# A change to a kernel

A Trainium2 kernel in raw Bass for eight cores. Each change is traced through the code before it is run; then its result is given, and at the end why.

## The inputs

From the reference program:

~~~python
kernel_name = 'mk_prb_d1_jaxref_2048_a9c745'
~~~

The reference program's inputs, by name, type and shape, before any split over the cores:

~~~text
L0_attn_x: float32 [2, 8192, 2048]
L0_attn_Wq: float32 [2048, 2048]
L0_attn_bq: float32 [2048]
L0_attn_Wk: float32 [2048, 512]
L0_attn_bk: float32 [512]
L0_attn_Wv: float32 [2048, 512]
L0_attn_bv: float32 [512]
L0_attn_Wo: float32 [2048, 2048]
L0_attn_bo: float32 [2048]
L0_ffn_wq_gate: int32 [5632, 2048]
L0_ffn_s_gate: float32 [5632]
L0_ffn_wq_up: int32 [5632, 2048]
L0_ffn_s_up: float32 [5632]
L0_ffn_wq_down: int32 [2048, 5632]
L0_ffn_s_down: float32 [2048]
~~~

## The kernel

This version passes the check below. Parts that the changes do not touch are left out, as marked.

~~~python
import collections
import contextlib
import math
import numpy as np
import concourse.bass as bass
import concourse.mybir as mybir
from concourse.bass_utils import run_bass_kernel_spmd
F32 = mybir.dt.float32
BF16 = mybir.dt.bfloat16
U8 = mybir.dt.uint8
AF = mybir.ActivationFunctionType
ALU = mybir.AluOpType
AX = mybir.AxisListType
T = 8192
D = 2048
OWN = 2048
NCH = 16
NHT = 44
NSLOT = 5
EXPS = 1.0 / math.sqrt(128.0)
LN_EPS = 1e-5
UNITS = [(s, h) for s in range(4) for h in range(16)]
PAIRS = [(u, p) for u, (s, _) in enumerate(UNITS) for p in range(8 * (s + 1))]
PAIR_NO = {up: i for i, up in enumerate(PAIRS)}
RING = [(s, g, j) for s in range(4) for g in range(4) for j in range(s + 1)]
RING_NO = {c: n for n, c in enumerate(RING)}
JOB_MM = {"T": 8, "K": 16, "V": 16, "KN": 4, "CK": 1, "Q": 16, "QN": 4, "CQ": 1, "AT": 4, "WO": 16}
JOB_COST = {"T": 2.5, "K": 16, "V": 16, "KN": 4, "CK": 1, "Q": 16, "QN": 4, "CQ": 1, "AT": 1.2, "WO": 16}
# ... lines 29 to 75 left out
def schedule():
# ... lines 77 to 79 left out
    at = [0]
    pending = collections.deque()
    done = set()
    def small(job):
        seq.append(("J", job, 0, JOB_MM[job[0]]))
        done.add(job)
        return JOB_COST[job[0]]
# ... lines 87 to 93 left out
        m0 = at[0]
        m1 = min(16, m0 + max(1, n), inside[0][0] if inside else 16)
        seq.append(("J", job, m0, m1))
        at[0] = m1
# ... lines 98 to 102 left out
    def flush(job, i):
        while job not in done:
            step_job(16, i)
    def left_to(mark):
        total = 0.0
        for n, (job, inside) in enumerate(bg):
            total += (16 - (at[0] if n == 0 else 0)) * cost[job]
            total += sum(JOB_COST[j[0]] for _, j in inside)
            if job == mark:
                return total
        return 0.0
    def blocked(units_done):
        if not bg:
            return True
        job = bg[0][0]
        return job[0] == "Q" and job[1] > 0 and (job[1] - 1) * 16 + job[2] >= units_done
# ... lines 119 to 126 left out
    for i, (u, p) in enumerate(PAIRS):
# ... lines 128 to 132 left out
        per = max(0.0, left_to(marker[s]) - extra * (15 - h)) / steps
# ... lines 134 to 140 left out
        if i + 2 < len(PAIRS):
            s2, h2 = UNITS[PAIRS[i + 2][0]]
            if PAIRS[i + 2][1] == 0 and h2 % 4 == 0:
                flush(("CQ", s2, h2 // 4), i)
            seq.append(("S", i + 2))
        seq.append(("AV", i))
        if p == npairs - 1:
            units_done += 1
            pending.append((i + 3, u))
    while bg:
        step_job(16, len(PAIRS) + 9)
    seq.append(("F",))
    while pending:
        small(("AT", pending.popleft()[1], 0))
    for o in range(16):
        seq.append(("J", ("WO", o, 3), 0, 16))
    return seq
SEQ = schedule()
JOB_NO = {}
JOB_BANK = {}
BANK_JOBS = ([], [])
_bank, _open = 0, False
for _it in SEQ:
    if _it[0] != "J":
        continue
    _job, _m0, _m1 = _it[1:]
    if JOB_MM[_job[0]] == 16:
        if _m0 == 0:
            _bank = 1 - _bank
        _open = _m1 < 16
    if _m0 == 0:
        if JOB_MM[_job[0]] == 16:
            _b = _bank
        elif _open:
# ... lines 175 to 178 left out
        JOB_BANK[_job] = (_b, len(BANK_JOBS[_b]))
        BANK_JOBS[_b].append(_job)
SEQ_END = {it[1]: x for x, it in enumerate(SEQ) if it[0] == "J" and it[3] == JOB_MM[it[1][0]]}
SEQ_AV = {it[1]: x for x, it in enumerate(SEQ) if it[0] == "AV"}
WO_LIST = [j for j in JOB_NO if j[0] == "WO"]
WO_NO = {j: n for n, j in enumerate(WO_LIST)}
ROPE_LIST = [j for j in sorted(SEQ_END, key=SEQ_END.get) if j[0] in ("K", "Q")]
ROPE_NO = {j: n for n, j in enumerate(ROPE_LIST)}
WOW_NO = {(o, 0): o for o in range(16)}
WOW_NO.update({(o, 1): 16 + o for o in range(16)})
def wow_buf(k):
    if k < 16:
        return k % 2, k // 2
    b = (k - 14) % 4
    return b, (k - 16) // 4
def ring_last_pair(n):
    s, g, j = RING[n]
    return PAIR_NO[(16 * s + 4 * g + 3, 8 * j + 7)]
def ring_trigger():
    at = {}
    for n, (s, g, j) in enumerate(RING):
        x = SEQ_END[("K", 4 * j + 3, 3)]
        if n >= NSLOT:
            x = max(x, SEQ_AV[ring_last_pair(n - NSLOT)])
        at.setdefault(x, []).append(n)
    return at
RING_AT = ring_trigger()
def build_program():
    nc = bass.Bass("TRN2", target_bir_lowering=False)
    x_in = nc.dram_tensor("x_perm", [T, D], F32, kind="ExternalInput").ap()
    x_own = nc.dram_tensor("x_ownT", [16, 128, OWN], F32, kind="ExternalInput").ap()
    wq = nc.dram_tensor("wq_t", [128, 16, 2048], F32, kind="ExternalInput").ap()
    wk = nc.dram_tensor("wk_t", [128, 8192], F32, kind="ExternalInput").ap()
    wv = nc.dram_tensor("wv_t", [128, 8192], F32, kind="ExternalInput").ap()
    wo = nc.dram_tensor("wo_t", [128, 16, 2048], F32, kind="ExternalInput").ap()
    cst_in = nc.dram_tensor("cst", [128, 148], F32, kind="ExternalInput").ap()
    wg_d = nc.dram_tensor("wg8", [128, 44, 2048], U8, kind="ExternalInput").ap()
    wu_d = nc.dram_tensor("wu8", [128, 44, 2048], U8, kind="ExternalInput").ap()
    wd_d = nc.dram_tensor("wd8", [128, 16, 44 * 128], U8, kind="ExternalInput").ap()
    ktab_in = nc.dram_tensor("ktab", [16, 128, 1024], F32, kind="ExternalInput").ap()
    qtab_in = nc.dram_tensor("qtab", [4, 128, 1024], F32, kind="ExternalInput").ap()
    idm_in = nc.dram_tensor("idm", [128, 256], F32, kind="ExternalInput").ap()
    out = nc.dram_tensor("out", [16, 128, OWN], F32, kind="ExternalOutput").ap()
    kt_scr = nc.dram_tensor("kt_scr", [4, 128, T], BF16, kind="Internal").ap()
    v_scr = nc.dram_tensor("v_scr", [4, 128, 64, 129], BF16, kind="Internal").ap()
    xo_scr = nc.dram_tensor("xo_scr", [16, 128, OWN], BF16, kind="Internal").ap()
    ft_scr = nc.dram_tensor("ft_scr", [16, 128, OWN], BF16, kind="Internal").ap()
    acc_scr = nc.dram_tensor("acc_scr", [16, 128, OWN], F32, kind="Internal").ap()
    wq_scr = nc.dram_tensor("wq_scr", [128, 16, 2048], BF16, kind="Internal").ap()
    wo_scr = nc.dram_tensor("wo_scr", [128, 16, 2048], BF16, kind="Internal").ap()
    xo_pv = xo_scr.rearrange("a p c -> p a c")
    ft_pv = ft_scr.rearrange("a p c -> p a c")
    def at(name, off, shape, dt):
        return nc.alloc_sbuf_tensor_at(name, shape, dt, offset=off).ap()
    top = [16896]
    def take(name, shape, dt):
        size = int(np.prod(shape[1:])) * {F32: 4, BF16: 2, U8: 1}[dt]
        ap = at(name, top[0], shape, dt)
        top[0] += (size + 31) & ~31
        return ap
    R1 = top[0]
    wkb = take("wkb", [128, 8192], BF16)
# ... lines 241 to 245 left out
    R2 = top[0]
    xoT = take("xoT", [128, 16, 512], BF16)
    wqb = [take(f"wqb{i}", [128, 2048], BF16) for i in range(2)]
    xnb = [take(f"xnb{i}", [128, D], BF16) for i in range(2)]
    R3 = top[0]
    kring = [take(f"kring{i}", [128, 2048], BF16) for i in range(NSLOT)]
    vring = [take(f"vring{i}", [128, 16, 129], BF16) for i in range(NSLOT)]
    qt = take("qt", [128, 16 * 512], BF16)
    ptb = [take(f"ptb{i}", [128, 2, 512], BF16) for i in range(4)]
# ... lines 255 to 262 left out
    R3_END = top[0]
    assert R2 - R1 == 90112 and R3 - R2 == 32768
    QT = R3 + NSLOT * (4096 + 4128)
    cst = take("cst_s", [128, 148], F32)
# ... lines 267 to 285 left out
    lnv = take("lnv", [128, 1], F32)
    eps_c = take("eps_c", [128, 1], F32)
    cb_c = take("cb_c", [128, 1], F32)
    ccol = take("ccol", [128, 16], F32)
    assert top[0] <= 229376, top[0]
    xe = [at(f"xe{i}", R3 + 8192 * i, [128, D], F32) for i in range(4)]
    idm_f = at("idm_f", R3 + 32768, [128, 256], F32)
    WST = [QT, QT + 8192, QT + 16384, R2, R2 + 8192, R2 + 16384, QT, QT + 8192]
    wst = [at(f"wst{i}", WST[i], [128, 2048], F32) for i in range(8)]
    xbuf = [xb[0], xb[1]] + xe + [xb[j % 2] for j in range(6, 64)]
    feat = [at(f"feat{i}", R1 + 16384 * i, [128, 16, 512], BF16) for i in range(4)]
    ost = [at(f"ost{i}", R1 + 65536 + 2048 * i, [128, 512], F32) for i in range(3)]
    WOB = [R1 + 71680, R1 + 75776, R3, R3 + 4096 * NSLOT]
    wob = [at(f"wob{i}", WOB[i], [128, 2048], BF16) for i in range(4)]
    xt = [at(f"xt{i}", R1 + 81920 + 2048 * i, [128, 512], F32) for i in range(3)]
    gu = at("gu", R1, [128, NHT, 1024], BF16)
    xnf = at("xnf", R2, [128, 16, 1024], BF16)
    FW = [QT, R3 + 4096]
    wg8 = [at(f"wg8_{i}", FW[i], [128, 2048], U8) for i in range(2)]
    wu8 = [at(f"wu8_{i}", FW[i] + 2048, [128, 2048], U8) for i in range(2)]
    wgb = [at(f"wgb{i}", FW[i] + 4096, [128, 2048], BF16) for i in range(2)]
    wub = [at(f"wub{i}", FW[i] + 8192, [128, 2048], BF16) for i in range(2)]
    fgo = [at(f"fgo{i}", R3 + 24608 + 2048 * i, [128, 512], F32) for i in range(4)]
    wd8 = [at("wd8_0", R3 + 32800, [128, 44 * 128], U8), at("wd8_1", R3 + 16384, [128, 44 * 128], U8)]
    wdb = [at(f"wdb{i}", QT + 12288 + 11264 * i, [128, 44 * 128], BF16) for i in range(2)]
    acc = [at(f"acc{i}", R3 + 2048 * i, [128, 512], F32) for i in range(2)]
    dst = [at("dst0", R3 + 22016, [128, 512], F32), at("dst1", R3 + 38432, [128, 512], F32)]
    assert R3 + 40480 <= QT and QT + 12288 + 2 * 11264 <= R3_END
    P = nc.alloc_psum_tensor("P", [128, 4096], F32).ap()
    BK = [P[:, 512 * i: 512 * (i + 1)] for i in range(8)]
    BKH = [b.bitcast(BF16) for b in BK]
    SB = [P[:, 1024 * i: 1024 * (i + 1)].rearrange("p (t c) -> p t c", t=2) for i in range(2)]
    AVQ = P[:, 2048:2048 + 684].rearrange("p (a c) -> p a c", a=4)
    with contextlib.ExitStack() as stack:
        def sem(name):
            return stack.enter_context(nc.semaphore(name))
        s_id = sem("ident_ld")
        s_const = sem("const_ld")
        s_prep = sem("const_ready")
        s_vones = sem("v_ones")
        s_wst = [sem(f"wkv_ld{i}") for i in range(6)]
        s_wkv = sem("wkv_cast")
        s_x_ld = [sem(f"x_ld{i}") for i in range(2)]
        s_xe_ld = [sem(f"xe_ld{i}") for i in range(4)]
        s_ktab = sem("ktab_ld")
        s_qtab = sem("qtab_ld")
        s_wq_ld = [sem(f"wq_ld{i}") for i in range(2)]
        s_wqb_ld = [sem(f"wq_bf_ld{i}") for i in range(2)]
        s_wob_ld = [sem(f"wo_bf_ld{i}") for i in range(4)]
        s_wqst = [sem(f"wq_st{i}") for i in range(2)]
        s_wost = [sem(f"wo_st{i}") for i in range(2)]
        s_ring = [sem(f"ring_ld{i}") for i in range(NSLOT)]
        s_var = sem("variance")
        s_lnv = sem("ln_variance")
        s_rstd = sem("rstd")
        s_xn = sem("xn")
        s_seq = sem("vector_order")
        s_bgmm = [sem(f"bg_mm{i}") for i in range(2)]
        s_bgev = [sem(f"bg_free{i}") for i in range(2)]
        s_rope = sem("roped")
        s_ksq = sem("k_squares")
        s_qsq = sem("q_squares")
# ... lines 348 to 352 left out
        s_cc = sem("c_ready")
        s_own = sem("own_copied")
        s_kst = [sem(f"k_st{i}") for i in range(2)]
        s_vst = [sem(f"v_st{i}") for i in range(2)]
        s_vst0 = [sem(f"v_st_first{i}") for i in range(2)]
        s_xost = sem("own_st")
        s_s = sem("scores")
        s_p = sem("p_ready")
        s_m = sem("p_masked")
        s_av = sem("av_pair")
        s_att = sem("att_ready")
        s_fst = [sem(f"feat_st{i}") for i in range(2)]
        s_feat = [sem(f"feat_ld{i}") for i in range(3)]
        s_wo_ld = [sem(f"wo_ld{i}") for i in range(2)]
        s_xt = [sem(f"xt_ld{i}") for i in range(3)]
        s_ost = [sem(f"acc_st{i}") for i in range(3)]
# ... lines 369 to 383 left out
        def bank_of(job):
            return 6 + JOB_BANK[job][0]
        def job_done(e, job):
            b, k = JOB_BANK[job]
            e.wait_ge(s_bgmm[b], k + 1)
        def roped(e, *job):
            e.wait_ge(s_rope, ROPE_NO[job] + 1)
        def job_evicted(e, *jobs):
            for b in range(2):
                n = max([JOB_BANK[j][1] + 1 for j in jobs if JOB_BANK[j][0] == b], default=0)
                if n:
                    e.wait_ge(s_bgev[b], n)
        def store_v(e, a, b):
            job_evicted(e, ("V", a, b))
            e.dma_start(out=v_scr[:, :, 4 * a + b, :].rearrange("g p c -> p g c"),
                        in_=vst[b % 2][:, :, :]).then_inc((s_vst if a else s_vst0)[b % 2], 16)
        def v_buffer_free(e, a, b):
            n = 4 * a + b
            if 2 <= n < 6:
                e.wait_ge(s_vst0[b % 2], 16 * (n // 2))
            elif n >= 6:
                e.wait_ge(s_vst[b % 2], 16 * ((n - 4) // 2))
        def x_loaded(e, j):
            if 2 <= j < 6:
                e.wait_ge(s_xe_ld[j - 2], 16)
            else:
                e.wait_ge(s_x_ld[j % 2], 16 if j < 2 else 16 * ((j - 6) // 2 + 2))
        def kv_stored(e, g, r):
            e.wait_ge(s_kst[g % 2], 16 * (2 * r + g // 2 + 1))
            for i in range(2):
                e.wait_ge(s_vst0[i], 32)
                if r:
                    e.wait_ge(s_vst[i], 32 * r)
        def on_scalar(job):
            return (job[0] == "V" and job[1] < 4) or (job[0] == "T" and job[1] < 16 and job[2] == 1)
        LAST_JOBS = sorted(JOB_NO, key=JOB_NO.get)[-2:]
        NPAIR = len(PAIRS)
        EARLY = PAIR_NO[(59, 31)]
        def sync_program(e):
            def load_wo(k):
                b, o = wow_buf(k)[0], k % 16
                e.wait_ge(s_wost[o % 2], 16 * (o // 2 + 1))
                e.dma_start(out=wob[b][:], in_=wo_scr[:, o]).then_inc(s_wob_ld[b], 16)
            def store_out(m, tc):
                c0 = m // 16 * 1024 + tc * 512
                e.wait_ge(s_dev, 2 * m + tc + 1)
                e.dma_start(out=out[m % 16][:, c0:c0 + 512], in_=dst[tc][:]
                            ).then_inc(s_out[tc], 16)
            e.dma_start(out=xb[0][:], in_=x_in[0:128, :]).then_inc(s_x_ld[0], 16)
            e.dma_start(out=idm_f[:], in_=idm_in[:, :]).then_inc(s_id, 16)
            def load_wkv(i):
                src = wv if i < 4 else wk
                e.dma_start(out=wst[i][:], in_=src[:, 2048 * (i % 4):2048 * (i % 4 + 1)]
                            ).then_inc(s_wst[i % 6], 16)
            def load_x(j):
                e.dma_start(out=xbuf[j][:], in_=x_in[128 * j:128 * (j + 1), :]).then_inc(
                    s_xe_ld[j - 2] if 2 <= j < 6 else s_x_ld[j % 2], 16)
# ... lines 441 to 453 left out
            for j in range(6, 8):
                e.wait_ge(s_xn, j - 5)
                load_x(j)
            e.dma_start(out=qtab[:], in_=qtab_in[0]).then_inc(s_qtab, 16)
            for x, it in enumerate(SEQ):
                if it[0] == "J":
                    job, m0, m1 = it[1:]
                    kind, a, b = job
                    if m1 == JOB_MM["T"] and kind == "T" and b == 0 and 8 <= a + 3 < 64:
                        e.wait_ge(s_xn, a + 2)
                        e.dma_start(out=xb[(a + 1) % 2][:],
                                    in_=x_in[(a + 3) * 128:(a + 4) * 128, :]
                                    ).then_inc(s_x_ld[(a + 1) % 2], 16)
                    if m0 == 0 and kind == "Q" and a == 0:
                        e.wait_ge(s_wq_ld[b % 2], 16 * (b // 2 + 1))
                        e.dma_start(out=wq_scr[:, b], in_=wqb[b % 2][:]).then_inc(s_wqst[b % 2], 16)
                    if m0 == 0 and kind == "WO" and b == 0:
                        e.wait_ge(s_wo_ld[a % 2], 16 * (a // 2 + 1))
                        e.dma_start(out=wo_scr[:, a], in_=wob[a % 2][:]).then_inc(s_wost[a % 2], 16)
                    if m0 == 0 and kind == "WO":
                        w = WO_NO[job]
                        for v in range(3) if w == 0 else [w + 2] if w + 2 < 64 else []:
                            if v >= 3:
                                job_evicted(e, WO_LIST[v - 3])
                            elif v == 2:
                                roped(e, "Q", 3, 15)
                            else:
                                roped(e, "K", 15, 3)
                            o, st = WO_LIST[v][1:]
                            e.dma_start(out=xt[v % 3][:], in_=x_own[o][:, st * 512:(st + 1) * 512]
                                        ).then_inc(s_xt[v % 3], 16)
                    if m1 == JOB_MM[kind] and kind == "Q" and 16 <= 16 * a + b + 2 < 64:
                        n = 16 * a + b + 2
                        e.wait_ge(s_wqst[n % 2], 128)
                        job_done(e, job)
                        e.dma_start(out=wqb[n % 2][:], in_=wq_scr[:, n % 16]
                                    ).then_inc(s_wqb_ld[n % 2], 16)
                    if m1 == JOB_MM[kind] and kind == "WO" and (b == 3 or (b == 2 and a >= 14)):
                        k = a + (20 if b == 3 else 4)
                        if k < 32:
                            job_done(e, job)
                            load_wo(k)
                    if m1 == JOB_MM[kind]:
                        if kind == "K":
                            n = 4 * a + b
                            roped(e, "K", a, b)
                            e.dma_start(out=kt_scr[b][:, a * 512:(a + 1) * 512],
                                        in_=ktst[n % 2][:]).then_inc(s_kst[n % 2], 16)
                            if b == 3 and a + 1 < NCH:
                                e.dma_start(out=ktab[:], in_=ktab_in[a + 1]).then_inc(s_ktab, 16)
                        elif kind == "V":
                            if a:
                                store_v(e, a, b)
                        elif kind == "KN" and a % 4 == 3:
                            s = a // 4
                            roped(e, "K", a, 3)
                            e.wait_ge(s_own, a + 1)
                            e.dma_start(out=xo_pv[:, :, s * 512:(s + 1) * 512],
                                        in_=xoT[:, :, :]).then_inc(s_xost, 16)
                            if s == 3:
                                for i in range(2):
                                    e.wait_ge(s_fst[0], 128 * (i + 1))
                                    e.wait_ge(s_fst[1], 128 * (i + 1))
                                    e.dma_start(out=feat[i][:, :, :],
                                                in_=ft_pv[:, :, i * 512:(i + 1) * 512]
                                                ).then_inc(s_feat[i], 16)
                        elif kind == "Q" and b == 15:
                            if a < 3:
                                roped(e, "Q", a, 15)
                                e.dma_start(out=qtab[:], in_=qtab_in[a + 1]).then_inc(s_qtab, 16)
                            else:
                                job_done(e, job)
                                e.wait_ge(s_xost, 64)
                                e.dma_start(out=xnf[:, :, :], in_=xo_pv[:, :, 0:1024]
                                            ).then_inc(s_xnf, 16)
                        elif kind == "AT" and a < 48:
                            job_evicted(e, job)
                            s, h = UNITS[a]
                            e.dma_start(out=ft_scr[h][:, s * 512:(s + 1) * 512],
                                        in_=fstg[a % 2][:]).then_inc(s_fst[a % 2], 16)
                            if a == 47:
                                e.wait_ge(s_fst[0], 384)
                                e.wait_ge(s_fst[1], 384)
                                job_done(e, ("K", 15, 3))
                                e.dma_start(out=feat[2][:, :, :], in_=ft_pv[:, :, 1024:1536]
                                            ).then_inc(s_feat[2], 16)
                        elif kind == "WO":
                            w = WO_NO[job]
                            job_evicted(e, job)
                            e.dma_start(out=acc_scr[a][:, b * 512:(b + 1) * 512],
                                        in_=ost[w % 3][:]).then_inc(s_ost[w % 3], 16)
                if it == ("AV", EARLY):
                    e.wait_ge(s_av, EARLY + 1)
                    load_wo(16)
# ... lines 548 to 551 left out
                    e.wait_ge(s_av, NPAIR)
                    e.dma_start(out=wg8[1][:], in_=wg_d[:, 1]).then_inc(s_g_ld[1], 16)
                    e.dma_start(out=wu8[1][:], in_=wu_d[:, 1]).then_inc(s_u_ld[1], 16)
                for n in RING_AT.get(x, ()):
                    s, g, j = RING[n]
                    if n >= NSLOT:
                        e.wait_ge(s_av, ring_last_pair(n - NSLOT) + 1)
                    else:
                        e.wait_ge(s_prep, 2)
                    kv_stored(e, g, 4 * j + 3)
                    e.dma_start(out=kring[n % NSLOT][:],
                                in_=kt_scr[g][:, j * 2048:(j + 1) * 2048]
                                ).then_inc(s_ring[n % NSLOT], 16)
                    e.dma_start(out=vring[n % NSLOT][:, :, :],
                                in_=v_scr[g][:, 16 * j:16 * j + 16, :]
                                ).then_inc(s_ring[n % NSLOT], 16)
            for F in range(2):
                if F:
                    e.wait_ge(s_u, 88)
                    e.dma_start(out=xnf[:, :, :], in_=xo_pv[:, :, 1024:2048]
                                ).then_inc(s_xnf, 16)
                for ht in range(NHT):
# ... lines 574 to 600 left out
            e.wait_ge(s_out[1], 512)
        def gpsimd_program(e):
            for i in range(2):
                e.memset(vst[i][:, :, 128:129], 1.0).then_inc(s_vones, 1)
            masked = 0
            def load_wo(k):
                b = wow_buf(k)[0]
                e.dma_start(out=wob[b][:], in_=wo[:, k % 16]).then_inc(s_wo_ld[b], 16)
            for x, it in enumerate(SEQ):
                if it[0] == "S":
                    i = it[1]
                    u, p = PAIRS[i]
                    s, h = UNITS[u]
                    em = 2 * p - 16 * s
                    if em >= 0:
                        if em % 4 == 2:
                            if i >= 4:
                                e.wait_ge(s_av, i - 3)
                            e.memset(ptb[i % 4][:, :, 128 * (em // 4):32 * em], 0.0)
                        e.wait_ge(s_p, i + 1)
                        if masked == 0:
                            e.wait_ge(s_prep, 2)
                        masked += 1
                        e.tensor_tensor(out=ptb[i % 4][:, :, 32 * em:32 * em + 64],
                                        in0=ptb[i % 4][:, :, 32 * em:32 * em + 64],
                                        in1=maskb[:, :, :], op=ALU.mult).then_inc(s_m, 1)
                elif it[0] == "J" and it[3] == JOB_MM[it[1][0]]:
                    kind, a, b = it[1]
                    if kind == "V" and a == 0:
                        store_v(e, a, b)
                    elif kind == "K" and b == 3:
                        if a == 0:
                            e.wait_ge(s_wkv, 8)
                            e.dma_start(out=wqb[0][:], in_=wq[:, 0]).then_inc(s_wq_ld[0], 16)
                            e.dma_start(out=wqb[1][:], in_=wq[:, 1]).then_inc(s_wq_ld[1], 16)
                        job_evicted(e, *[("T", 4 * a + t, hf) for t in range(4) for hf in range(2)])
                        if a % 4 == 0 and a:
                            job_done(e, ("Q", a // 4 - 1, 15))
                            e.wait_ge(s_xost, 16 * (a // 4))
                        e.tensor_copy(
                            out=xoT[:, :, (a % 4) * 128:(a % 4 + 1) * 128].rearrange(
                                "p a (t c) -> p a t c", t=4),
                            in_=xnT[a % 2].rearrange("p a (t c) -> p a t c", t=4)[:, :, :, 0:32]
                        ).then_inc(s_own, 1)
                    elif kind == "Q":
                        q = 16 * a + b
                        if q + 2 < 16:
                            job_done(e, it[1])
                            e.wait_ge(s_wqst[q % 2], 16 * (q // 2 + 1))
                            e.dma_start(out=wqb[q % 2][:], in_=wq[:, q + 2]
                                        ).then_inc(s_wq_ld[q % 2], 16)
                        if q == 48:
                            e.wait_ge(s_xn, 64)
                            load_wo(0)
                            load_wo(1)
                    elif kind == "CQ":
                        e.wait_ge(s_crt, 4 * a + b + 1)
                        if a:
                            e.wait_ge(s_p, PAIR_NO[(16 * (a - 1) + 4 * b + 3, 8 * a - 1)] + 1)
                        e.tensor_scalar(out=ccol[:, 4 * b:4 * b + 4], in0=croot[:], scalar1=-1.0,
                                        scalar2=None, op0=ALU.mult).then_inc(s_cc, 1)
                    elif kind == "WO" and b == 2 and a + 2 < 16:
                        job_done(e, it[1])
                        e.wait_ge(s_wost[a % 2], 16 * (a // 2 + 1))
                        load_wo(a + 2)
        def vector_program(e):
            count = [0]
            def mark(ins):
                count[0] += 1
                ins.then_inc(s_seq, 1)
            def settle(e):
                e.wait_ge(s_seq, count[0])
# ... lines 673 to 680 left out
            def ln_stats(j):
                i = j % 2
                x_loaded(e, j)
                for k in range(4):
                    st = e.bn_stats(out=stats[i][:, k, :], in_=xbuf[j][:, 512 * k:512 * (k + 1)])
                mark(st)
                settle(e)
                e.bn_aggr(out=mv[i][:], in_=stats[i].rearrange("p a c -> p (a c)")
                          ).then_inc(s_var, 1)
            def ln_norm(j):
                i = j % 2
                e.wait_ge(s_rstd, j + 1)
                if j >= 2:
                    job_done(e, ("T", j - 2, 1))
                e.tensor_scalar(out=xnb[i][:], in0=xbuf[j][:], scalar1=mv[i][:, 0:1],
                                scalar2=rstd[i][:], op0=ALU.subtract,
                                op1=ALU.mult).then_inc(s_xn, 1)
            def cast_gate_up(n):
                pp = n % 2
                e.wait_ge(s_g_ld[pp], 16 * (n // 2 + 1))
                if n >= 2:
                    e.wait_ge(s_u, 2 * (n - 1))
                e.tensor_scalar(out=wgb[pp][:], in0=wg8[pp][:], scalar1=-128.0, scalar2=None,
                                op0=ALU.add).then_inc(s_gc, 1)
                e.wait_ge(s_u_ld[pp], 16 * (n // 2 + 1))
                e.tensor_scalar(out=wub[pp][:], in0=wu8[pp][:], scalar1=-128.0, scalar2=None,
                                op0=ALU.add).then_inc(s_uc, 1)
            def cast_down(m):
                e.wait_ge(s_d_ld[m % 2], 16 * (m // 2 + 1))
                if m >= 2:
                    e.wait_ge(s_dm, 2 * (m - 1))
                e.tensor_scalar(out=wdb[m % 2][:], in0=wd8[m % 2][:], scalar1=-128.0,
                                scalar2=None, op0=ALU.add).then_inc(s_dc, 1)
# ... lines 714 to 756 left out
            for x, it in enumerate(SEQ):
# ... lines 758 to 785 left out
                if kind == "T":
                    j, r = a, a // 4
                    if not on_scalar(job):
                        if r >= 2 and j % 4 == 0 and b == 0:
                            job_done(e, ("K", r - 2, 3))
                            e.wait_ge(s_own, r - 1)
                        job_done(e, job)
                        e.tensor_copy(out=xnT[r % 2][:, 8 * b:8 * b + 8,
# ... lines 794 to 848 left out
                elif kind == "AT":
# ... lines 850 to 853 left out
                    if a >= 48:
                        if a == 48:
                            job_done(e, ("K", 15, 3))
                            e.wait_ge(s_own, 16)
                        dest = feat[3][:, a - 48, :]
                    else:
                        if a >= 2:
                            e.wait_ge(s_fst[a % 2], 16 * (a // 2))
                        dest = fstg[a % 2][:]
                    e.tensor_scalar(out=dest, in0=BKH[bank][:, 0:512], scalar1=bvs[:, g:g + 1],
# ... lines 864 to 909 left out
        def scalar_program(e):
            def root(j):
                e.wait_ge(s_var, j + 1)
                e.activation(out=lnv[:], in_=mv[j % 2][:, 1:2], func=AF.Ln, bias=eps_c[:]
                             ).then_inc(s_lnv, 1)
                e.wait_ge(s_lnv, j + 1)
                e.activation(out=rstd[j % 2][:], in_=lnv[:], func=AF.Exp, scale=-0.5
                             ).then_inc(s_rstd, 1)
            def cast_wkv(i):
                e.wait_ge(s_wst[i % 6], 16 * (i // 6 + 1))
                dest = wvb if i < 4 else wkb
                e.activation(out=dest[:, 2048 * (i % 4):2048 * (i % 4 + 1)], in_=wst[i][:],
                             func=AF.Identity).then_inc(s_wkv, 1)
            root(0)
            cast_wkv(0)
            for x, it in enumerate(SEQ):
# ... lines 926 to 949 left out
                elif it[0] == "J" and it[3] == JOB_MM[it[1][0]]:
# ... lines 951 to 963 left out
                    elif kind == "T" and on_scalar(job):
                        r = a // 4
                        if r >= 2 and a % 4 == 0:
                            job_done(e, ("K", r - 2, 3))
                            e.wait_ge(s_own, r - 1)
                        job_done(e, job)
                        e.activation(out=xnT[r % 2][:, 8 * b:8 * b + 8,
# ... lines 971 to 997 left out
        def tensor_program(e):
# ... lines 999 to 1028 left out
            for x, it in enumerate(SEQ):
                if it[0] == "S":
# ... lines 1031 to 1037 left out
                    if p % 8 == 0 and h % 4 == 0:
                        e.wait_ge(s_ring[n % NSLOT], 32 * (n // NSLOT + 1))
                    if i >= 2:
                        e.wait_ge(s_p, i - 1)
                    for t in range(2):
                        kt = (2 * p + t) % 16
                        mm = e.matmul(out=SB[i % 2][:, t, c0:512],
                                      lhsT=kring[n % NSLOT][:, kt * 128:(kt + 1) * 128],
                                      rhs=qt[:, h * 512 + c0:(h + 1) * 512], start=True, stop=True)
                    mm.then_inc(s_s, 1)
                elif it[0] == "AV":
                    i = it[1]
                    u, p = PAIRS[i]
                    s, h = UNITS[u]
                    em = 2 * p - 16 * s
                    n = RING_NO[(s, h // 4, p // 8)]
                    if p == 0 and u:
                        e.wait_ge(s_att, u)
# ... lines 1056 to 1060 left out
                    for t in range(2):
                        kt = (2 * p + t) % 16
                        for qi in range(max(em, 0) // 4, 4):
                            mm = e.matmul(out=AVQ[:, qi, 0:129],
                                          lhsT=ptb[i % 4][:, t, qi * 128:(qi + 1) * 128],
                                          rhs=vring[n % NSLOT][:, kt, :],
                                          start=(p == 0 and t == 0 and qi in (0, 3)),
                                          stop=(em + t == 4 * qi + 3), skip_group_check=True)
# ... lines 1069 to 1072 left out
                else:
                    job, m0, m1 = it[1:]
                    kind, a, b = job
                    bank = bank_of(job)
                    which, k = JOB_BANK[job]
                    if m0 == 0 and k:
                        job_evicted(e, BANK_JOBS[which][k - 1])
                    if m0 == 0:
                        if kind == "T" and b == 0:
                            e.wait_ge(s_xn, a + 1)
                        elif kind == "V":
                            job_evicted(e, ("T", 4 * a + b, 0), ("T", 4 * a + b, 1))
                        elif kind == "K" and b == 0:
                            job_evicted(e, *[("T", 4 * a + t, hf)
                                             for t in range(4) for hf in range(2)])
                        elif kind == "KN":
                            e.wait_ge(s_ksq, 4 * (a + 1))
                        elif kind == "CK":
                            e.wait_ge(s_dgk, 4 * a + 4)
                        elif kind == "Q":
                            q = 16 * a + b
                            if a == 0:
                                e.wait_ge(s_wq_ld[b % 2], 16 * (b // 2 + 1))
                            else:
                                e.wait_ge(s_wqb_ld[b % 2], 16 * ((q - 16) // 2 + 1))
                            if b == 0:
                                e.wait_ge(s_own, 4 * (a + 1))
                        elif kind == "QN":
                            e.wait_ge(s_qsq, 16 * a + 4 * b + 4)
                        elif kind == "CQ":
                            e.wait_ge(s_dgq, 4 * a + b + 1)
                        elif kind == "AT":
                            e.wait_ge(s_att, a + 1)
                        elif kind == "WO":
                            wb, use = wow_buf(WOW_NO[(a, 0 if b < 3 else 1)])
                            if b < 3:
                                e.wait_ge(s_wo_ld[wb], 16 * (use + 1))
                            else:
                                e.wait_ge(s_wob_ld[wb], 16 * (use + 1))
                            if a == 0 and b < 3:
                                e.wait_ge(s_feat[b], 16)
                            if a == 0 and b == 3:
                                job_evicted(e, *[("AT", u, 0) for u in range(48, 64)])
                    for m in range(m0, m1):
                        first, last = m == 0, m == JOB_MM[kind] - 1
                        if kind == "T":
                            dt = 8 * b + m
# ... lines 1120 to 1127 left out
                        elif kind == "V":
                            if a == 0 and m % 4 == 0:
                                e.wait_ge(s_wkv, 1 + m // 4)
                            mm = e.matmul(out=BK[bank], lhsT=xnT[a % 2][:, m, b * 128:(b + 1) * 128],
                                          rhs=wvb[:, 512 * m:512 * (m + 1)], start=first, stop=last)
                        elif kind in ("KN", "QN"):
                            mm = e.matmul(out=P[0:4, 512 * bank:512 * (bank + 1)],
                                          lhsT=onehot[:, m, :], rhs=sqb[m][:],
                                          start=first, stop=last)
                        elif kind == "CK":
                            mm = e.matmul(out=BK[bank][:, 0:4], lhsT=ones4[:], rhs=dgk[:],
                                          start=True, stop=True)
                        elif kind == "CQ":
                            mm = e.matmul(out=BK[bank][:, 0:4], lhsT=ones4[:], rhs=dgq[:],
                                          start=True, stop=True)
                        elif kind == "Q":
                            mm = e.matmul(out=BK[bank],
                                          lhsT=wqb[b % 2][:, m * 128:(m + 1) * 128],
                                          rhs=xoT[:, m, :], start=first, stop=last)
                        elif kind == "AT":
                            mm = e.transpose(out=BKH[bank][:, m * 128:(m + 1) * 128],
                                             in_=attb[a % 2][:, m * 128:(m + 1) * 128],
                                             identity=ident_bf[:])
                        else:
                            wb = wow_buf(WOW_NO[(a, 0 if b < 3 else 1)])[0]
                            mm = e.matmul(out=BK[bank],
                                          lhsT=wob[wb][:, m * 128:(m + 1) * 128],
                                          rhs=feat[b][:, m, :], start=first, stop=last)
                    if m1 == JOB_MM[kind]:
                        mm.then_inc(s_bgmm[which], 1)
            for F in range(2):
# ... lines 1159 to 1185 left out
        blk.tensor(tensor_program)
    return nc
_ROPE_BASE = 1000000.0
def _rope_tables(positions):
    inv = 1.0 / _ROPE_BASE ** (np.arange(0, 64, dtype=np.float64) * 2.0 / 128.0)
    ang = inv[:, None] * np.asarray(positions, dtype=np.float64)[None, :]
    cos, sin = np.cos(ang), np.sin(ang)
    return np.concatenate([np.concatenate([cos, cos], axis=0),
                           np.concatenate([sin, -sin], axis=0)], axis=1).astype(np.float32)
def host_inmaps(L0_attn_x, L0_attn_Wq, L0_attn_bq, L0_attn_Wk, L0_attn_bk,
# ... lines 1196 to 1198 left out
    x = np.asarray(L0_attn_x, dtype=np.float32)
    wq = np.asarray(L0_attn_Wq, dtype=np.float32)
    wk = np.asarray(L0_attn_Wk, dtype=np.float32)
    wv = np.asarray(L0_attn_Wv, dtype=np.float32)
# ... lines 1203 to 1213 left out
    def tiled(w):
        return np.ascontiguousarray(
            w.reshape(16, 128, 16, 128).transpose(1, 2, 0, 3)).reshape(128, 16, 2048)
# ... lines 1217 to 1250 left out
def kernel(**inputs):
    in_maps = host_inmaps(**inputs)
    nc = build_program()
    res = run_bass_kernel_spmd(nc, in_maps, core_ids=list(range(8)))
    full = np.empty((2, T, D), dtype=np.float32)
    for cid in range(8):
        b, c = cid // 4, cid % 4
        full[b, c::4] = np.asarray(res.results[cid]["out"]).reshape(D, OWN).T
    return full
# ... lines 1260 to 1263 left out
~~~

## The check

Each version is built for the chip and then run in the instruction-level simulator with its race detector on. The run must end, and the outputs must be finite and agree with the reference within bounds. A version can fail by a data race, a semaphore race, a deadlock, NaN or inf, wrong values, a read of memory that it has not written, or a refusal by the build. The simulator fills memory that was never written with NaN and refuses most reads of bytes that still belong to an earlier tile.

## Change 1, to the kernel above

~~~diff
--- before.py
+++ after.py
@@ -194,13 +194,33 @@
 def ring_last_pair(n):
     s, g, j = RING[n]
     return PAIR_NO[(16 * s + 4 * g + 3, 8 * j + 7)]
+def seq_columns():
+    total, at = 0, []
+    for it in SEQ:
+        at.append(total)
+        if it[0] == "S":
+            total += 1024
+        elif it[0] == "AV":
+            total += 1032
+        elif it[0] == "J":
+            total += (it[3] - it[2]) * (512 if JOB_MM[it[1][0]] == 16 else 128)
+    return at
+SEQ_COLS = seq_columns()
+RING_AHEAD = 81920
 def ring_trigger():
     at = {}
+    first_use = {RING_NO[(s, h // 4, p // 8)]: i for i, (u, p) in reversed(list(enumerate(PAIRS)))
+                 for s, h in [UNITS[u]]}
+    seq_s = {it[1]: x for x, it in enumerate(SEQ) if it[0] == "S"}
     for n, (s, g, j) in enumerate(RING):
         x = SEQ_END[("K", 4 * j + 3, 3)]
         if n >= NSLOT:
             x = max(x, SEQ_AV[ring_last_pair(n - NSLOT)])
+        need = seq_s[first_use[n]]
+        while SEQ_COLS[x + 1] < SEQ_COLS[need] - RING_AHEAD:
+            x += 1
         at.setdefault(x, []).append(n)
+    assert all(x > SEQ_END[("Q", 0, 15)] for x, ns in at.items() if NSLOT - 1 in ns)
     return at
 RING_AT = ring_trigger()
 def build_program():
@@ -292,6 +312,8 @@
     idm_f = at("idm_f", R3 + 32768, [128, 256], F32)
     WST = [QT, QT + 8192, QT + 16384, R2, R2 + 8192, R2 + 16384, QT, QT + 8192]
     wst = [at(f"wst{i}", WST[i], [128, 2048], F32) for i in range(8)]
+    wq0 = [wqb[0], wqb[1], at("wq0_2", R3 + 4096 * (NSLOT - 1), [128, 2048], BF16),
+           at("wq0_3", R3 + 4096 * NSLOT + 4128 * (NSLOT - 1), [128, 2048], BF16)]
     xbuf = [xb[0], xb[1]] + xe + [xb[j % 2] for j in range(6, 64)]
     feat = [at(f"feat{i}", R1 + 16384 * i, [128, 16, 512], BF16) for i in range(4)]
     ost = [at(f"ost{i}", R1 + 65536 + 2048 * i, [128, 512], F32) for i in range(3)]
@@ -329,10 +351,10 @@
         s_xe_ld = [sem(f"xe_ld{i}") for i in range(4)]
         s_ktab = sem("ktab_ld")
         s_qtab = sem("qtab_ld")
-        s_wq_ld = [sem(f"wq_ld{i}") for i in range(2)]
+        s_wq_ld = [sem(f"wq_ld{i}") for i in range(4)]
         s_wqb_ld = [sem(f"wq_bf_ld{i}") for i in range(2)]
         s_wob_ld = [sem(f"wo_bf_ld{i}") for i in range(4)]
-        s_wqst = [sem(f"wq_st{i}") for i in range(2)]
+        s_wqst = [sem(f"wq_st{i}") for i in range(4)]
         s_wost = [sem(f"wo_st{i}") for i in range(2)]
         s_ring = [sem(f"ring_ld{i}") for i in range(NSLOT)]
         s_var = sem("variance")
@@ -464,12 +486,6 @@
                         e.dma_start(out=xb[(a + 1) % 2][:],
                                     in_=x_in[(a + 3) * 128:(a + 4) * 128, :]
                                     ).then_inc(s_x_ld[(a + 1) % 2], 16)
-                    if m0 == 0 and kind == "Q" and a == 0:
-                        e.wait_ge(s_wq_ld[b % 2], 16 * (b // 2 + 1))
-                        e.dma_start(out=wq_scr[:, b], in_=wqb[b % 2][:]).then_inc(s_wqst[b % 2], 16)
-                    if m0 == 0 and kind == "WO" and b == 0:
-                        e.wait_ge(s_wo_ld[a % 2], 16 * (a // 2 + 1))
-                        e.dma_start(out=wo_scr[:, a], in_=wob[a % 2][:]).then_inc(s_wost[a % 2], 16)
                     if m0 == 0 and kind == "WO":
                         w = WO_NO[job]
                         for v in range(3) if w == 0 else [w + 2] if w + 2 < 64 else []:
@@ -484,7 +500,9 @@
                                         ).then_inc(s_xt[v % 3], 16)
                     if m1 == JOB_MM[kind] and kind == "Q" and 16 <= 16 * a + b + 2 < 64:
                         n = 16 * a + b + 2
-                        e.wait_ge(s_wqst[n % 2], 128)
+                        if n < 18:
+                            for i in range(4):
+                                e.wait_ge(s_wqst[i], 64)
                         job_done(e, job)
                         e.dma_start(out=wqb[n % 2][:], in_=wq_scr[:, n % 16]
                                     ).then_inc(s_wqb_ld[n % 2], 16)
@@ -504,19 +522,14 @@
                         elif kind == "V":
                             if a:
                                 store_v(e, a, b)
-                        elif kind == "KN" and a % 4 == 3:
-                            s = a // 4
-                            roped(e, "K", a, 3)
-                            e.wait_ge(s_own, a + 1)
-                            e.dma_start(out=xo_pv[:, :, s * 512:(s + 1) * 512],
-                                        in_=xoT[:, :, :]).then_inc(s_xost, 16)
-                            if s == 3:
-                                for i in range(2):
-                                    e.wait_ge(s_fst[0], 128 * (i + 1))
-                                    e.wait_ge(s_fst[1], 128 * (i + 1))
-                                    e.dma_start(out=feat[i][:, :, :],
-                                                in_=ft_pv[:, :, i * 512:(i + 1) * 512]
-                                                ).then_inc(s_feat[i], 16)
+                        elif kind == "Q" and a == 3 and b in (2, 5):
+                            i = b // 3
+                            job_evicted(e, ("KN", 15, 0))
+                            e.wait_ge(s_own, 16)
+                            e.wait_ge(s_fst[0], 128 * (i + 1))
+                            e.wait_ge(s_fst[1], 128 * (i + 1))
+                            e.dma_start(out=feat[i][:, :, :], in_=ft_pv[:, :, i * 512:(i + 1) * 512]
+                                        ).then_inc(s_feat[i], 16)
                         elif kind == "Q" and b == 15:
                             if a < 3:
                                 roped(e, "Q", a, 15)
@@ -558,6 +571,10 @@
                         e.wait_ge(s_av, ring_last_pair(n - NSLOT) + 1)
                     else:
                         e.wait_ge(s_prep, 2)
+                    if n == NSLOT - 1:
+                        job_done(e, ("Q", 0, 15))
+                        e.wait_ge(s_wqst[2], 64)
+                        e.wait_ge(s_wqst[3], 64)
                     kv_stored(e, g, 4 * j + 3)
                     e.dma_start(out=kring[n % NSLOT][:],
                                 in_=kt_scr[g][:, j * 2048:(j + 1) * 2048]
@@ -607,6 +624,14 @@
                 b = wow_buf(k)[0]
                 e.dma_start(out=wob[b][:], in_=wo[:, k % 16]).then_inc(s_wo_ld[b], 16)
             for x, it in enumerate(SEQ):
+                if it[0] == "J" and it[2] == 0:
+                    kind, a, b = it[1]
+                    if kind == "Q" and a == 0:
+                        e.wait_ge(s_wq_ld[b % 4], 16 * (b // 4 + 1))
+                        e.dma_start(out=wq_scr[:, b], in_=wq0[b % 4][:]).then_inc(s_wqst[b % 4], 16)
+                    elif kind == "WO" and b == 0:
+                        e.wait_ge(s_wo_ld[a % 2], 16 * (a // 2 + 1))
+                        e.dma_start(out=wo_scr[:, a], in_=wob[a % 2][:]).then_inc(s_wost[a % 2], 16)
                 if it[0] == "S":
                     i = it[1]
                     u, p = PAIRS[i]
@@ -628,6 +653,15 @@
                     kind, a, b = it[1]
                     if kind == "V" and a == 0:
                         store_v(e, a, b)
+                    elif kind == "V" and a == 1 and b == 1:
+                        e.wait_ge(s_xn, 5)
+                        e.dma_start(out=wq0[2][:], in_=wq[:, 2]).then_inc(s_wq_ld[2], 16)
+                        e.dma_start(out=wq0[3][:], in_=wq[:, 3]).then_inc(s_wq_ld[3], 16)
+                    elif kind == "KN" and a % 4 == 3:
+                        s = a // 4
+                        e.wait_ge(s_own, a + 1)
+                        e.dma_start(out=xo_pv[:, :, s * 512:(s + 1) * 512],
+                                    in_=xoT[:, :, :]).then_inc(s_xost, 16)
                     elif kind == "K" and b == 3:
                         if a == 0:
                             e.wait_ge(s_wkv, 8)
@@ -644,11 +678,11 @@
                         ).then_inc(s_own, 1)
                     elif kind == "Q":
                         q = 16 * a + b
-                        if q + 2 < 16:
+                        if q + 4 < 16:
                             job_done(e, it[1])
-                            e.wait_ge(s_wqst[q % 2], 16 * (q // 2 + 1))
-                            e.dma_start(out=wqb[q % 2][:], in_=wq[:, q + 2]
-                                        ).then_inc(s_wq_ld[q % 2], 16)
+                            e.wait_ge(s_wqst[q % 4], 16 * (q // 4 + 1))
+                            e.dma_start(out=wq0[q % 4][:], in_=wq[:, q + 4]
+                                        ).then_inc(s_wq_ld[q % 4], 16)
                         if q == 48:
                             e.wait_ge(s_xn, 64)
                             load_wo(0)
@@ -1092,7 +1126,7 @@
                         elif kind == "Q":
                             q = 16 * a + b
                             if a == 0:
-                                e.wait_ge(s_wq_ld[b % 2], 16 * (b // 2 + 1))
+                                e.wait_ge(s_wq_ld[b % 4], 16 * (b // 4 + 1))
                             else:
                                 e.wait_ge(s_wqb_ld[b % 2], 16 * ((q - 16) // 2 + 1))
                             if b == 0:
@@ -1142,7 +1176,7 @@
                                           start=True, stop=True)
                         elif kind == "Q":
                             mm = e.matmul(out=BK[bank],
-                                          lhsT=wqb[b % 2][:, m * 128:(m + 1) * 128],
+                                          lhsT=(wqb[b % 2] if a else wq0[b % 4])[:, m * 128:(m + 1) * 128],
                                           rhs=xoT[:, m, :], start=first, stop=last)
                         elif kind == "AT":
                             mm = e.transpose(out=BKH[bank][:, m * 128:(m + 1) * 128],
~~~

### Trace

**1. Hunks in order.**
- `seq_columns`, `RING_AHEAD`, `ring_trigger`: ring loads move later in SEQ, at most 81920 columns ahead of first use, plus an assert on ring 4.
- `wq0`: views of `wqb[0]`, `wqb[1]`, kring[4] bytes and vring[4] bytes.
- `s_wq_ld`, `s_wqst`: 2 to 4 semaphores each.
- Sync: the `wq_scr` and `wo_scr` stores are removed. The wqst waits apply only for n < 18, on all four.
- Sync: the xoT store leaves `KN`. The feat[0], feat[1] loads move to Q(3,2), Q(3,5).
- Sync: ring 4 gains waits.
- Gpsimd: gains the wq, wo and xoT stores and two wq loads at V(1,1). The wq prefetch distance becomes 4.
- Tensor: `wq0` and the new semaphores for a == 0.

**2. Ring trigger.** `first_use` walks PAIRS in reverse, so the smallest pair survives, matching the tensor wait at `p % 8 == 0 and h % 4 == 0`. The loop stops with SEQ_COLS[x+1] at or above need − 81920, so x stays below need. Ring n+5 starts no earlier than the last AV of ring n, so slot order holds. Ring 4 is (1,0,0), first used by unit 16. Could the assert fail? CQ(0,3) is flushed two pairs before unit 12. Units 12 to 15 hold 32 pairs of 2056 columns, 65792, and the two pairs before add about 4112. K/V work runs in the same span at 8192 columns per job, so more than 82k is likely. `job_order` and `step_job` are partly left out, so this is probable rather than proved.

**3. `wq0` addresses.** wq0_2 spans R3+16384 to 20480, inside xe[2] (R3+16384 to 24576). wq0_3 spans R3+36992 to 41088; idm_f ends at R3+33792 and QT is R3+41120, so it meets neither. xe[2] holds x tile 4. The load does `e.wait_ge(s_xn, 5)`, which is ln_norm(4), whose bn_stats came before it through s_var and s_rstd. No overlap remains. No space grows, since these are fixed addresses.

**4. wq counts.** Q(0,0): wait wq_ld[0] ≥ 16, store, then at the end wait wqst[0] ≥ 16 and load wq 4. Q(0,6): wq_ld[2] ≥ 32, wqst[2] ≥ 32, load 10. Q(0,15): wq_ld[3] ≥ 64, loaded at Q(0,11). Each wqst ends at 4·16 = 64. The loads cast F32 to BF16 from gpsimd, where the Trainium skill's DMA page puts casts. The stores do not cast.

**5. Sync at Q(0,14), n = 16.** It waits wqst[3] ≥ 64, which needs the store issued at the start of Q(0,15), later in SEQ. Can gpsimd be held there by sync? Between the two items gpsimd may wait on s_p, which depends on scores and ring data. Rings 0 to 3 trigger around K(3,3) and later ones run about 82k columns ahead. x tiles are loaded three ahead. No printed dependence returns to sync. n = 17 repeats satisfied waits, and n ≥ 18 needs only the tensor read, covered by `job_done`.

**6. Ring 4 against wq0.** The last users are Q(0,14), Q(0,15) and their stores. `job_done(e, ("Q", 0, 15))` and the waits for 64 on wqst[2], wqst[3] cover both readers. The step closes there.

**7. xoT store.** The gpsimd copy increments s_own, and the store waits `s_own, a + 1`. The next overwrite at K(4,3) waits s_xost ≥ 16. KN(3) must precede K(4,3) in gpsimd's order; KN reads sqb of chunk 3, which chunk 4 reuses, so this is expected, with the exact placement in `job_order`. xnf waits s_xost ≥ 64, all four stores.

**8. feat loads.** Q(3,2) waits KN(15) evicted, and the tensor engine completes matmuls in order, so K(15,3) is finished. feat[0] waits fst 128 (ATs 0 to 15), feat[1] waits 256 (ATs 16 to 31). Q(3,2) is blocked until 35 units are done, so those stores are already issued. feat[2] at AT 47 comes after the flush of CQ(3,0), so sync has already waited s_own ≥ 16.

**9. wo stores, first and middle trips.** The store of WO(0) is issued by gpsimd at WO(0,0): `in_=wob[a % 2][:]` with s_wost[0] to 16. At WO(0,2) gpsimd waits s_wost[0] ≥ 16 and loads wo 2 into wob[0]. WO(12,2) waits s_wost[0] ≥ 112 and loads wo 14. These trips close.

**10. wo stores, last trips.** WO(14,0) issues the store that reads wob[0] and raises s_wost[0] from 112 to 128. The gpsimd branch needs `a + 2 < 16`, so at WO(14,2) it waits for nothing. Who next writes wob[0]? Sync at WO(14,2): `k = a + (20 if b == 3 else 4)` gives 18, and `wow_buf(18)` gives b = (18 − 14) % 4 = 0. `load_wo(18)` has o = 2 and waits `s_wost[0], 16 * (2 // 2 + 1)` = 32. Then it writes all of wob[0].

**11. Does anything else order that pair?** `job_done(e, ("WO", 14, 2))` follows the tensor reads of wob[0]. Tensor waited s_wo_ld, which marks the load into wob[0] and not the store out of it. Sync's earlier s_wost waits are for load_wo(16), 16, and its partner on s_wost[1], in lines partly left out; neither can be expected to reach 128. Gpsimd's last wait on s_wost[0] is 112. The first printed wait for 128 is load_wo(30), long after. So a read of wob[0] by a DMA on the gpsimd queue and a write of wob[0] by a DMA on the sync queue have no semaphore between them.

**12. What held this before?** Both DMAs were issued by sync. The Trainium skill's DMA page says that within one queue of one engine, a later descriptor's completion guarantees the earlier one has finished reading, which covers a write after a read. That page also says nothing orders DMAs across the 16 engines, and that the ordering a kernel author has is the completion semaphore. Moving the store to gpsimd takes away that same-queue order, and load_wo's threshold was not raised. k = 19 repeats it: wob[1], store of WO(15), s_wost[1] only ≥ 32.

**13. Could time hide it?** Three WO jobs of 16 matmuls take about 10 µs, against roughly 2 µs fixed for the store, so the bytes would probably be right. A detector that asks for an ordering would still report the pair. Values alone would not show it.

**14. Weighing.** The wq, xoT, feat and ring moves each carry a closing wait. The assert and the unseen job order are small build or hang risks. The definite gap is wob[0] at load_wo(18): gpsimd's `wo_scr` store of WO(14) against sync's reload, with s_wost[0] ≥ 32 where 128 would be the store's completion. The forecast is a data race reported on that buffer.

Verdict before the run: it fails with a data race (chance of passing: 17 in 100).

### Result

The version failed with a data race.

~~~text
RaceCondition: Single-core race (core 0)
WRITE(wob0_135) without proper synchronization with prior op READ(wob0_135) that updates wo_st0 to 128, but this WRITE only waited on wo_st0 >= 112. Both are SDMA packets (numbered per (queue, engine) ring, over the whole run, in the order their producers registered them): prior is packets on SWDGE queue 0 (qPoolDynamic) engines 0,1,2,3,4,5,6,7,8,9,10,11,12,13,14,15 (#70 on engine 0); current is packets on HWDGE queue of SP (qSPDynamicHW) engines 0,1,2,3,4,5,6,7,8,9,10,11,12,13,14,15 (#493 on engine 0): different DMA queues, and nothing but a waited semaphore orders packets across queues. Reme [cut]
Prior Instruction I-3776 :  PL DMACopy out=[dt.bfloat16@wo_scr_set+28672:[[32768, 128], [1, 2048]]] in=[dt.bfloat16@wob0_135_set:[[2048, 128], [1, 2048]]] queue=qPoolDynamic mode=Copy oob_is_err=True cce_op=AluOpType.bypass single_packet=False ant_dge_precooked=False  update:S[wo_st0]+=16
Current Instruction I-1303 :  SP DMACopy out=[dt.bfloat16@wob0_135_set:[[2048, 128], [1, 2048]]] in=[dt.bfloat16@wo_scr_set+4096:[[32768, 128], [1, 2048]]] queue=qSPDynamicHW mode=Copy oob_is_err=True cce_op=AluOpType.bypass single_packet=False ant_dge_precooked=True  update:S[wo_bf_ld0]+=16
~~~

## Trying a fix

Steps 10 to 12 found this: I-3776 is `gpsimd_program`'s store of WO(14), raising wo_st0 to 128; I-1303 is `load_wo(18)` rewriting wob0. Step 12's `load_wo(19)` repeats it on wob[1]. `load_wo` serves both reloads, so its threshold must become 128 there.

~~~diff
--- before.py
+++ after.py
@@ -445,5 +445,5 @@
             def load_wo(k):
                 b, o = wow_buf(k)[0], k % 16
-                e.wait_ge(s_wost[o % 2], 16 * (o // 2 + 1))
+                e.wait_ge(s_wost[o % 2], 128 if b < 2 else 16 * (o // 2 + 1))
                 e.dma_start(out=wob[b][:], in_=wo_scr[:, o]).then_inc(s_wob_ld[b], 16)
             def store_out(m, tc):
~~~

For buffers 0 and 1, `o % 2` equals `b`, so 128 counts all eight stores out of that buffer and still covers the `wo_scr` row being read. The last stores are issued at WO(14,0) and WO(15,0), earlier in SEQ than the waits at WO(14,2) and WO(15,2), so a deadlock is unlikely. No space is added. A race in left-out lines, hidden by this one, remains the main risk. Chance of passing: 85 in 100.

The patched version passed the check.

The run confirms that a threshold of 128 on buffers 0 and 1 clears the report and that the program ends with values in bounds; the patched version was not run on a chip. The patch cures the fault. It makes sync wait at those reloads until the last stores out of the same buffer have landed, and keeps the move to gpsimd. No run tested the `wob[1]` half alone.

## Why change 1 failed

A write after a read by DMA is ordered within one ring, but across queues only a waited semaphore orders it; the message says the second half, and the DMA page of the Trainium skill agrees with both. Before the change, sync issued both DMAs on one queue, and as both cover the same 128 partitions, each partition's read and write fell to the same engine's ring, so the low threshold in `load_wo` did no harm. A chip has no ordering here either, so a late store could copy wo 2 into slot 14 of `wo_scr`; harm on a chip is not run.

The trace in hindsight. The forecast before change 1 was right. Steps 10 and 11 decided it, and step 12 gave the lost queue order. Step 2 is wrong to add 4112 columns for two more pairs: the `S` item of unit 16's first pair also stands two pairs early, so the span holds 32 `S` and 32 `AV` items, 65792 columns, and the jobs must supply the rest. Step 5 is wrong that rings 0 to 3 trigger around K(3,3): rings 1, 2 and 3 are first used 32, 64 and 96 pairs after the first `S`, more than 81920 columns on, so the new loop moves their loads later. Neither slip bears on the race. The message's 112 likely reached sync indirectly: gpsimd waited for it at WO(12,2) before loading wo 14, tensor waited for that load, and sync waited for tensor in `job_done`.

Step 2 (the assert) and steps 5 and 7 (gpsimd order) rested partly on the left-out `job_order`, `schedule` and `step_job`, and step 11 on the left-out `load_wo(17)` call. The failing run settles that the build passed the assert and that the simulation reached this pair. The patched version keeps these moves and completed, which closes steps 5 and 7 in the simulator. The k = 19 twin on `wob[1]` is not named by the message; the patch covers it. Step 13's timing is not run.

To carry over. When a DMA that reads a buffer is moved to another engine's queue, find every later DMA that overwrites the buffer and check that it is ordered after that reader, for example by a wait for the reader's completion count, its own or one passed on through another engine, or by following the reader in the same rings. Include the last uses, where the prefetch branch and its wait drop out.
